# A change to a kernel

A Trainium2 kernel in raw Bass. Each change is traced through the code before it is run; then its result is given, and at the end why.

## The inputs

From the reference program:

~~~python
kernel_name = 'mk_xattn_seq_d1_seqx_r2_d8e81a'
~~~

The reference program's inputs, by name, type and shape:

~~~text
x: float32 [32, 512, 512]
ctx_1024: float32 [32, 77, 512]
mask_BxS2_ik0: int32 [32, 77]
L0_xattn_edge_fea: float32 [1]
L0_xattn_wq: float32 [512, 512]
L0_xattn_bq: float32 [512]
L0_xattn_wk: float32 [512, 512]
L0_xattn_bk: float32 [512]
L0_xattn_wv: float32 [512, 512]
L0_xattn_bv: float32 [512]
L0_xattn_gamma: float32 [512]
L0_xattn_beta: float32 [512]
~~~

## The kernel

This version passes the check below. Parts that the changes do not touch are left out, as marked.

~~~python
from contextlib import ExitStack
import concourse.bass as bass
from concourse import mybir
F32 = mybir.dt.float32
F32R = mybir.dt.float32r
I32 = mybir.dt.int32
ALU = mybir.AluOpType
ACT = mybir.ActivationFunctionType
AX = mybir.AxisListType
P = 128
HEADS = 16
PAD = float(-2**32 + 1)
LN_EPS = 1e-5
BANK = 512
DMA = 16
def at_least(eng, sem, value):
    if isinstance(value, int) and value <= 0:
        return
    eng.wait_ge(sem, value)
def xattn(nc, x, xT, ctxT, mask, wqT, bq, wkT, bk, wvT, bv, gamma, beta, out):
    B, T, D = x.shape
    S = mask.shape[2]
    DH = D // HEADS
    KC = D // P
    NG = D // P
# ... lines 26 to 33 left out
    CB = 8
    KDMA = 3 * HG * DMA
    QDMA = 3 * DMA
    CR = CB * S
    CHUNKS = B // CB
# ... lines 39 to 44 left out
    VT = -(-CR // P)
    LATE = 3
    v_n = [min(P, CR - P * j) for j in range(VT)]
# ... lines 48 to 61 left out
    with ExitStack() as whole:
# ... lines 63 to 72 left out
        xT_raw = sb(whole, "xT_raw", [P, KC, T], F32)
# ... lines 74 to 84 left out
        keep_v = sb(whole, "keep_v", [P, VT, HEADS], F32)
# ... lines 86 to 90 left out
        q_moved = [sem(f"q_moved_{i}") for i in range(2)]
        x_hi_ready = sem("x_hi_ready")
        x_lo_ready = sem("x_lo_ready")
# ... lines 94 to 111 left out
        ones_set = sem("ones_set")
# ... lines 113 to 117 left out
        ctx_hi_ready = sem("ctx_hi_ready")
        ctx_lo_ready = sem("ctx_lo_ready")
# ... lines 120 to 126 left out
        k_copied = sem("k_copied")
        v_done = sem("v_done")
        v_biased = sem("v_biased")
        v_copied = sem("v_copied")
        k_stored = [sem(f"k_stored_{i}") for i in range(2)]
        v_stored = sem("v_stored")
        with ExitStack() as one:
# ... lines 134 to 145 left out
            v_out = sb(one, "v_out", [P, VT, HEADS, VW], F32)
# ... lines 147 to 161 left out
            def first_stage_of_sync(sp):
# ... lines 163 to 173 left out
                def load(c):
                    sp.wait_ge(ctx_hi_ready, c)
                    sp.wait_ge(ctx_lo_ready, c)
                    sp.dma_start(ctx_raw[:], ctx_src[:, :, c, :]).then_inc(ctx_loaded, DMA)
                def store_keys(c, half):
                    sp.wait_ge(k_copied, c * 2 * NG + (half + 1) * NG)
                    sp.dma_start(k_dram[c * CB + half * HB:c * CB + half * HB + HB
                                        ].rearrange("b p w m s -> p b (w m s)"),
                                 k_out[:, half * HB:half * HB + HB, :, :, :].bitcast(F32).rearrange(
                                     "p b w m s -> p b (w m s)")
                                 ).then_inc(k_stored[half], DMA)
# ... lines 185 to 201 left out
                def store_values(c, first, end):
                    for j in range(first, end):
                        sp.wait_ge(v_copied, c * VT + j + 1)
                        sp.dma_start(v_dram[c * CR + P * j:c * CR + P * j + v_n[j], :],
                                     v_out[0:v_n[j], j, :, :].rearrange("p h w -> p (h w)")
                                     ).then_inc(v_stored, DMA)
# ... lines 208 to 212 left out
                for c in range(CHUNKS):
                    if c + 2 < CHUNKS:
                        load(c + 2)
                    if c == 3:
                        sp.wait_ge(x_hi_ready, KC)
                        sp.wait_ge(x_lo_ready, KC)
# ... lines 219 to 224 left out
                    if c == 1:
                        sp.wait_ge(k_stored[0], DMA)
                        load_keys(0)
                    store_values(c, 0, 3 if c < CHUNKS - 1 else LATE)
                    store_keys(c, 1)
                    if c < CHUNKS - 1:
                        store_values(c, 3, VT)
            def first_stage_of_gpsimd(pool):
# ... lines 233 to 242 left out
                def centre_keys(c, half):
                    for m in range(NG):
                        n = (2 * c + half) * NG + m
# ... lines 246 to 253 left out
                def keep_values(c):
                    if c == 0:
                        pool.wait_ge(keep_v_ready, VT)
                        for j in range(VT):
                            pool.tensor_copy(v_out[0:v_n[j], j, :, DH], keep_v[0:v_n[j], j, :]).then_inc(ones_set, 1)
                        pool.wait_ge(ones_set, VT)
                    for j in range(VT if c < CHUNKS - 1 else LATE):
                        n = v_n[j]
                        pool.wait_ge(v_biased, c * VT + j + 1)
# ... lines 263 to 265 left out
                    if c == CHUNKS - 1:
                        for k in range(2, KC):
                            pool.wait_ge(x_hi_ready, KC + k + 1)
                            pool.tensor_tensor(x_lo1[:, k, :], xT_raw[:, k, :], x_hi1[:, k, :], ALU.subtract
                                               ).then_inc(x_lo_ready, 1)
                for c in range(CHUNKS):
# ... lines 272 to 277 left out
                    if c == 2:
                        pool.wait_ge(x_hi_ready, KC)
                        for k in range(KC):
                            pool.tensor_tensor(x_lo0[:, k, :], xT_raw[:, k, :], x_hi0[:, k, :], ALU.subtract
                                               ).then_inc(x_lo_ready, 1)
# ... lines 283 to 285 left out
                pool.wait_ge(x_lo_ready, 2 * KC)
            def first_stage_of_scalar(act):
                def high(c):
                    act.wait_ge(ctx_loaded, (c + 1) * DMA)
                    at_least(act, k_done, (c - 1) * 2 * NG)
                    at_least(act, v_done, (c - 1) * VT)
                    first = HR if c == 0 else 0
                    act.copy(ctx_hi[c % 2][:, :, first:CR], ctx_raw[:, :, first:CR]).then_inc(ctx_hi_ready, 1)
                def keys(c, half):
                    at_least(act, k_stored[half], DMA * c)
                    for m in range(NG):
                        n = (2 * c + half) * NG + m
# ... lines 298 to 300 left out
                        act.copy(k_out[:, half * HB:half * HB + HB, 0, m, :],
                                 k_part[:, n % KS, :, :, :].rearrange("p c i s -> p (c i) s")
                                 ).then_inc(k_hi_copied, 1)
                def move_first_half():
                    act.wait_ge(q_hi_ready, 4)
                    act.dma_start(q_a[QW:P, 0:2, :].bitcast(F32), q_a[0:DH, 0:2, :].bitcast(F32)).then_inc(q_moved[0], DMA)
                    act.dma_start(q_c[QW:P, 0:2, :].bitcast(F32), q_a[DH:2 * DH, 0:2, :].bitcast(F32)).then_inc(q_moved[0], DMA)
                    act.dma_start(q_b[0:DH, 0:2, :].bitcast(F32), q_b[QW:P, 0:2, :].bitcast(F32)).then_inc(q_moved[0], DMA)
# ... lines 309 to 323 left out
                for c in range(CHUNKS):
                    if c == 0:
                        keys(0, 0)
                    if c > 0 and c + 1 < CHUNKS:
                        high(c + 1)
                    if c == 0:
                        act.wait_ge(keep_turned, 1)
                        for j in range(VT):
# ... lines 332 to 339 left out
                    if c == 1:
                        for k in range(KC):
                            act.wait_ge(xT_loaded[k], DMA)
                            act.copy(x_hi0[:, k, :], xT_raw[:, k, :]).then_inc(x_hi_ready, 1)
                act.wait_ge(k_done, 2 * NG * CHUNKS)
                for k in range(KC):
                    act.wait_ge(xT_loaded[k], 2 * DMA)
                    act.copy(x_hi1[:, k, :], xT_raw[:, k, :]).then_inc(x_hi_ready, 1)
# ... lines 348 to 356 left out
            def first_stage_of_vector(dve):
                def low(c):
                    first = HR if c == 0 else 0
                    dve.wait_ge(ctx_hi_ready, c + 1)
                    dve.tensor_tensor(ctx_lo[c % 2][:, :, first:CR], ctx_raw[:, :, first:CR],
                                      ctx_hi[c % 2][:, :, first:CR], ALU.subtract).then_inc(ctx_lo_ready, 1)
                def centre_of_keys(n):
                    c, half, m = n // (2 * NG), n // NG % 2, n % NG
                    slot = n % KS
                    dve.wait_ge(k_done, n + 1)
                    at_least(dve, k_copied, n + 1 - KS)
# ... lines 368 to 380 left out
                def low_keys_out(n):
                    c, half, m = n // (2 * NG), n // NG % 2, n % NG
                    at_least(dve, k_stored[half], DMA * c)
                    dve.wait_ge(k_hi_copied, n + 1)
                    dve.tensor_tensor(k_out[:, half * HB:half * HB + HB, 1, m, :],
                                      k_part[:, n % KS, :, :, :].rearrange("p c i s -> p (c i) s"),
                                      k_out[:, half * HB:half * HB + HB, 0, m, :], ALU.subtract
                                      ).then_inc(k_copied, 1)
                def keys(c, half):
                    first = 2 * c * NG
                    for n in range(first + half * NG, first + half * NG + NG):
# ... lines 392 to 394 left out
                        if half == 1:
                            low_keys_out(n - NG)
                def bias_values(c, j):
                    n = v_n[j]
                    dve.wait_ge(v_done, c * VT + j + 1)
                    dve.tensor_tensor(v_out[0:n, j, :, 0:DH],
                                      v_ps[(c * VT + j) % 4][0:n, :].rearrange("p (h w) -> p h w", h=HEADS),
                                      bv_all[0:n, :].rearrange("p (h w) -> p h w", h=HEADS),
                                      ALU.add).then_inc(v_biased, 1)
# ... lines 404 to 412 left out
                def values(c):
                    at_least(dve, v_stored, DMA * VT * c)
                    for j in range(VT if c < CHUNKS - 1 else LATE):
# ... lines 416 to 418 left out
                    if c < CHUNKS - 1:
                        return
                    for j in range(LATE, NG):
                        low_keys_out(2 * c * NG + NG + j)
                    for k in range(2):
                        dve.wait_ge(x_hi_ready, KC + k + 1)
                        dve.tensor_tensor(x_lo1[:, k, :], xT_raw[:, k, :], x_hi1[:, k, :], ALU.subtract
                                          ).then_inc(x_lo_ready, 1)
                    for g in range(2):
                        first_low(g)
                def first_chunk():
# ... lines 430 to 441 left out
                    bias_values(0, VT - 1)
# ... lines 443 to 477 left out
                for c in range(CHUNKS):
# ... lines 479 to 483 left out
                    if c + 1 < CHUNKS:
# ... lines 485 to 488 left out
            def first_stage_of_tensor(pe):
                terms = [(0, 1), (1, 0), (0, 0)]
                def key_products(c, half, m, k):
                    ctx_part = (ctx_hi[c % 2], ctx_lo[c % 2])
                    for n, (a, b) in enumerate(terms):
                        mm = pe.matmul(k_ps[m][:, 0:HR], (wk_hi, wk_lo)[a][:, k, P * m:P * m + P],
                                       ctx_part[b][:, k, half * HR:half * HR + HR],
# ... lines 496 to 498 left out
                def turn_keep():
                    pe.wait_ge(ident_set, 1)
                    pe.wait_ge(rows_step, 3)
                    for j in range(VT):
# ... lines 503 to 506 left out
                def first_queries(g):
                    pe.wait_ge(wq_hi_ready, 1)
                    pe.wait_ge(wq_lo_ready, 1)
                    pe.wait_ge(x_hi_ready, KC)
                    pe.wait_ge(x_lo_ready, KC)
                    pe.wait_ge(k_masked, 2 * NG * CHUNKS)
# ... lines 513 to 523 left out
                for c in range(CHUNKS):
                    pe.wait_ge(ctx_hi_ready, c + 1)
                    pe.wait_ge(ctx_lo_ready, c + 1)
                    for half in range(1 if c == 0 else 0, 2):
                        for m in range(NG):
                            pe.wait_ge(k_masked, (2 * c + half - 1) * NG + m + 1)
                            for k in range(KC):
                                key_products(c, half, m, k)
# ... lines 532 to 535 left out
                    for j in range(VT if c < CHUNKS - 1 else LATE):
                        if (c, j) == (0, 3):
                            pe.wait_ge(keep_v_ready, VT)
                        at_least(pe, v_biased, c * VT + j - 3)
                        for k in range(KC):
                            for n, (a, b) in enumerate(terms):
                                mm = pe.matmul(v_ps[(c * VT + j) % 4][0:v_n[j], :],
# ... lines 543 to 545 left out
                        mm.then_inc(v_done, 1)
# ... lines 547 to 587 left out
        with ExitStack() as two:
# ... lines 589 to 604 left out
            v_late = sb(two, "v_late", [P, VT - LATE, HEADS, VW], F32)
# ... lines 606 to 618 left out
            def real(b):
                return not isinstance(b, int) or 0 <= b < B
            TURNS_AHEAD = ([], [], [2], [])
            TURNS_BEHIND = ([0], [1], [3], [4])
            def is_last(b):
                return isinstance(b, int) and b == B - 1
# ... lines 625 to 644 left out
            def q_of_step(s):
                half, u = (s + 2) // 4, (s + 2) % 4
                return (half + 1) // 2, (0 if half == 1 else 2) + u // 2, u % 2
            def in_phase_one(b):
                return isinstance(b, int) and b == 0
            def drained_in_phase_one(b, g):
                return isinstance(b, int) and b == 0 and g < NG - 1
            def split_in_phase_one(b):
                return isinstance(b, int) and b <= 1
            def steps(eng, body):
                for a in range(-1, 4):
                    body(a, a % 2)
                with eng.Fori(2, B // 2 - 1) as pair:
                    body(pair * 2, 0)
                    body(pair * 2 + 1, 1)
                for a in range(B - 2, B):
                    body(a, a % 2)
            block = two.enter_context(nc.Block())
            @block.sync
            def _(sp):
                first_stage_of_sync(sp)
                def load_v(b, h):
                    if v_buffer(b, h) < 2:
                        at_least(sp, pv_done, b * 8 + (4 * h - 4))
                    if isinstance(b, int) and b == 0:
                        sp.wait_ge(zeros_set, 3)
                    for i, row, hd, key, n in pieces:
                        col = (hd - first_head[i]) * VW
                        sp.dma_start(v_tiles[v_buffer(b, h)][row:row + n, i, col:col + VW],
                                     v_rows[b, key:key + n, HH * h + hd, :]).then_inc(v_loaded[v_buffer(b, h)], DMA)
                def store(b, t, par):
                    if is_last(b):
                        sp.wait_ge(last_ready if t > 0 else first_ready, max(t, 1))
                    else:
                        sp.wait_ge(out_ready, pool_rows(b, t))
                    sp.dma_start(out[b, P * t:P * t + P, :], y[par][:, t, :]).then_inc(out_stored[par], DMA)
                def load_keys(b, par):
                    at_least(sp, scores_done, b * 8 - 8)
                    if isinstance(b, int) and b == 1:
                        sp.wait_ge(keys_zeroed, 2)
                    for ac in range(2):
                        for h in range(3):
                            rows = slice(DH * h, DH * h + DH)
                            sp.dma_start(k_ac[par][rows, ac, :, h, 0:S].bitcast(F32), k_dram[b, rows, 0, :, :]
                                         ).then_inc(k_loaded[par], DMA)
                        rows = slice(DH * ac, DH * ac + DH)
                        sp.dma_start(k_ac[par][QW:P, ac, :, ac, 0:S].bitcast(F32), k_dram[b, rows, 1, :, :]
                                     ).then_inc(k_loaded[par], DMA)
                    for q in range(2):
                        sp.dma_start(k_b[par][DH * q:DH * q + DH, :, 1, 0:S].bitcast(F32), k_dram[b, QW:P, 0, :, :]
                                     ).then_inc(k_loaded[par], DMA)
                        rows = slice(DH * (q + 2), DH * (q + 2) + DH)
                        sp.dma_start(k_b[par][rows, :, q, 0:S].bitcast(F32), k_dram[b, rows, 1, :, :]
                                     ).then_inc(k_loaded[par], DMA)
# ... lines 699 to 712 stand in the diff
                        at_least(sp, x_hi_ready, a * 4 + 8)
                        at_least(sp, x_lo_ready, a * 4 + 8)
                        for k in range(KC):
                            sp.dma_start(xT_raw[:, k, :], xT[a + 2, P * k:P * k + P, :]).then_inc(xT_loaded[k], DMA)
                    if real(a - 1):
                        load_v(a - 1, 1)
                    if isinstance(a, int) and a == 1:
                        for j in range(LATE, VT):
                            sp.wait_ge(v_copied, VT * CHUNKS - (VT - j) + 1)
                            row = (CHUNKS - 1) * CR + P * j
                            sp.dma_start(v_dram[row:row + v_n[j], :],
                                         v_late[0:v_n[j], j - LATE, :, :].rearrange("p h w -> p (h w)")
                                         ).then_inc(v_stored, DMA)
                    if isinstance(a, int) and a == 2:
                        sp.wait_ge(v_stored, DMA * VT * CHUNKS)
                    if real(a - 1):
                        at_least(sp, resid_done, a * 4 - 4)
                        sp.dma_start(x_rows[:], x[a - 1].rearrange("(t p) d -> p t d", p=P)
                                     ).then_inc(x_loaded, DMA)
                    if real(a + 1) and not in_phase_one(a + 1) and not keys_first:
                        load_keys(a + 1, 1 - par)
                    if real(a - 3):
                        store(a - 3, 1, 1 - par)
                        store(a - 3, 2, 1 - par)
                        store(a - 3, 3, 1 - par)
                    if real(a):
                        load_v(a, 0)
                    if real(a - 2):
                        store(a - 2, 0, par)
                    if is_last(a):
                        sp.wait_ge(x_lo_ready, B * KC)
                        sp.dma_start(xT_raw[:], x[LAST].rearrange("(t p) d -> p t d", p=P)
                                     ).then_inc(x_last_loaded, DMA)
                        load_v(a, 1)
                steps(sp, step)
                for t in range(1, TT):
                    store(LAST - 2, t, LAST_PAR)
                for t in range(TT - 1):
                    store(LAST - 1, t, 1 - LAST_PAR)
                for t in range(TT):
                    store(LAST, t, LAST_PAR)
                store(LAST - 1, TT - 1, 1 - LAST_PAR)
                for par in range(2):
                    sp.wait_ge(out_stored[par], DMA * TT * B // 2)
            @block.tensor
            def _(pe):
                first_stage_of_tensor(pe)
                terms = [(0, 1), (1, 0), (0, 0)]
                def q_half(b, g, part, par, turn_between):
                    if part == 0:
                        pe.wait_ge(x_hi_ready, b * 4 + 4)
                        pe.wait_ge(x_lo_ready, b * 4 + 4)
# ... lines 765 to 777 left out
                def late_values(j, part):
                    if j > LATE:
                        pe.wait_ge(v_biased, VT * CHUNKS - (VT - j))
# ... lines 781 to 785 left out
                    if part == 1:
                        mm.then_inc(v_done, 1)
                def scores(b, h, t, par):
                    pe.wait_ge(q_hi_ready, b * 8 + (4 * h + 4))
                    pe.wait_ge(q_lo_ready, b * 8 + (4 * h + 4))
                    pe.wait_ge(q_moved[h], (b + 1) * QDMA)
# ... lines 792 to 817 left out
                    for i in range(NT):
                        w = tile_rows[i]
                        bank = tail_turn_rest(t)[0:w, 0:P] if i == NT - 1 else tail_turn_bank(t)[0:w, P * i:P * i + P]
                        mm = pe.transpose(bank, probs[1][:, t, P * i:P * i + w], ident[:, :])
                    mm.then_inc(tail_turned, 1)
                def product(b, h, t):
                    if is_last(b) and h == 1:
                        pe.wait_ge(tail_pt_ready, 2 * t + 2)
                    else:
                        pe.wait_ge(pt_ready, b * (2 * NT) + (NT * h + NT))
                    if v_buffer(b, h) == 2:
                        pe.wait_ge(v_loaded[2], DMA * len(pieces))
                    else:
                        pe.wait_ge(v_loaded[h], (b + 1) * (DMA * len(pieces)))
                    if is_last(b):
                        u = 4 * h + t
                        if u > 0:
                            pe.wait_ge(attn_ready, b * 8 + (u - 1))
                    else:
                        if isinstance(b, int) and b == 0 and h == 0 and t == 0:
                            pe.wait_ge(v_biased, VT * CHUNKS)
                        at_least(pe, attn_ready, b * 8 + (4 * h + t))
                    for i in range(NT):
                        w, col = tile_rows[i], first_head[i] * VW
                        mm = pe.matmul(bank_of(b, t)[:, col:col + tile_cols[i]],
                                       pt_of(b, h)[0:w, i, P * t:P * t + P],
                                       v_tiles[v_buffer(b, h)][0:w, i, 0:tile_cols[i]], start=(i == 0),
                                       stop=(i == NT - 1), skip_group_check=True)
                    mm.then_inc(pv_done, 1)
                def step(a, par):
                    for s in range(8):
                        h, t = s // 4, s % 4
                        ahead, g, part = q_of_step(s)
                        between = [(a - 1 + h, 1 - h, i) for i in TURNS_AHEAD[t]] if real(a - 1 + h) else []
                        if real(a + ahead) and not in_phase_one(a + ahead):
                            q_half(a + ahead, g, part, (par + ahead) % 2, between)
                            between = []
                        for i in between:
                            turn(*i)
                        if real(a):
                            scores(a, h, t, par)
                        if isinstance(a, int) and a == 0:
                            if s in LATE_STEPS:
                                u = LATE_STEPS.index(s)
                                late_values(LATE + u // 2, u % 2)
                        if real(a - 1 + h):
                            for i in TURNS_BEHIND[t]:
# ... lines 865 to 871 stand in the diff
                tail_turn(1)
                product(LAST, 0, 1)
                product(LAST, 0, 2)
                product(LAST, 0, 3)
                tail_turn(2)
                product(LAST, 1, 0)
                tail_turn(3)
                for t in range(1, TT):
                    product(LAST, 1, t)
            @block.vector
            def _(dve):
                first_stage_of_vector(dve)
                def o_heads(b, t):
                    return bank_of(b, t)[:, 0:HH * VW].rearrange("p (h w) -> p h w", w=VW)
                def invert_sums(b, h, t):
                    u = 4 * h + t
                    dve.wait_ge(pv_done, b * 8 + (u + 1))
                    dve.reciprocal(inv_sum[:, u, :], o_heads(b, t)[:, :, DH]).then_inc(inv_ready, 1)
                def scale_attn(b, h, t, par):
                    u = 4 * h + t
                    dve.wait_ge(inv_ready, b * 8 + (u + 1))
                    if h == 0:
                        at_least(dve, scaled, b * 4 + (t - 7))
                    dve.tensor_tensor(attn[par][:, t, HH * DH * h:HH * DH * (h + 1)].rearrange(
                                          "p (h w) -> p h w", w=DH),
                                      o_heads(b, t)[:, :, 0:DH],
                                      inv_sum[:, u, :].unsqueeze(2).broadcast_to([P, HH, DH]),
                                      ALU.mult).then_inc(attn_ready, 1)
                def row_stats(b, t, par):
                    dve.wait_ge(resid_done, b * 4 + (t + 1))
                    dve.bn_stats(stats[:, t, :], attn[par][:, t, :]).then_inc(stats_done, 1)
                def mean_and_var(b, t):
                    dve.bn_aggr(meanvar[:, t, :], stats[:, t, :]).then_inc(meanvar_done, 1)
                def row_factors(b):
                    dve.wait_ge(meanvar_done, b * 4 + 4)
                    at_least(dve, normed, b * 4)
                    dve.tensor_scalar(var_eps[:], meanvar[:, :, 1], LN_EPS, None, ALU.add
                                      ).then_inc(var_ready, 1)
                    dve.tensor_scalar(neg_mean[:], meanvar[:, :, 0], -1.0, None, ALU.mult
                                      ).then_inc(var_ready, 1)
                def read_out(b, h, t, par):
                    invert_sums(b, h, t)
                    scale_attn(b, h, t, par)
                def add_last_row(t):
                    dve.wait_ge(attn_ready, LAST * 8 + (5 + t))
                    dve.wait_ge(x_in_bank, t + 1)
                    dve.tensor_tensor(attn[LAST_PAR][:, t, :], attn[LAST_PAR][:, t, :], x_bank(t), ALU.add
# ... lines 919 to 950 left out
                    dve.wait_ge(scores_done, b * 8 + (u + 1))
                    dve.tensor_reduce(row_max[:, u, :].rearrange("p (j h) -> p j h", j=2), score_heads(t),
                                      AX.X, ALU.max).then_inc(max_ready, 1)
                def subtract_max(b, h, t):
                    u = 4 * h + t
                    dve.wait_ge(max_ready, b * 8 + (u + 1))
                    if t == 0:
                        at_least(dve, turned, b * (2 * NT) + (NT * h - NT))
                    dve.tensor_tensor(probs[h][:, t, :].rearrange("p (j h s) -> p j h s", j=2, s=S), score_heads(t),
                                      row_max[:, u, :].rearrange("p (j h) -> p j h", j=2).unsqueeze(3).broadcast_to(
                                          [P, 2, HG, S]), ALU.subtract).then_inc(shifted, 1)
                def step(a, par):
                    for s in range(8):
                        h, t = s // 4, s % 4
                        last = None
                        if s == 0 and real(a - 2):
                            last = (a - 2, 1, 3)
                        if s > 0 and real(a - 1):
                            last = (a - 1, (s - 1) // 4, (s - 1) % 4)
                        if last is not None:
                            invert_sums(*last)
                        if last is not None:
                            scale_attn(*last, par if s == 0 else 1 - par)
                        if s % 2 == 0:
                            ahead, g, part = q_of_step((s - 1) % 8)
                            behind = a - 1 if s == 0 else a
                            if real(behind + ahead) and not drained_in_phase_one(behind + ahead, g):
                                q_low(behind + ahead, g)
                        rows = None
                        if real(a - 2) and s < 2:
                            rows = (a - 2, 2 + s)
                            row_stats(*rows, par)
                        if real(a - 1) and s >= 6 and not is_last(a):
                            rows = (a - 1, s - 6)
                            row_stats(*rows, 1 - par)
                        if rows is not None:
                            dve.wait_ge(stats_done, rows[0] * 4 + (rows[1] + 1))
                        if real(a):
                            maximum(a, h, t)
                        if rows is not None:
                            mean_and_var(*rows)
                        if real(a):
                            subtract_max(a, h, t)
                        if s == 1 and real(a - 2) and not is_last(a):
                            row_factors(a - 2)
                        if isinstance(a, int) and a == 0 and s in LATE_STEPS[1::2]:
# ... lines 997 to 1003 stand in the diff
                                              ALU.add).then_inc(v_biased, 1)
                        if s >= 6 and is_last(a):
                            tail_stats(a - 1, s - 6, 1 - par)
                steps(dve, step)
                read_out(LAST - 1, 1, 3, 1 - LAST_PAR)
                read_out(LAST, 0, 0, LAST_PAR)
                read_out(LAST, 0, 1, LAST_PAR)
                tail_stats(LAST - 1, 2, 1 - LAST_PAR)
                read_out(LAST, 0, 2, LAST_PAR)
                tail_stats(LAST - 1, 3, 1 - LAST_PAR)
                read_out(LAST, 0, 3, LAST_PAR)
                for t in range(TT):
                    read_out(LAST, 1, t, LAST_PAR)
                    add_last_row(t)
                    tail_stats(LAST, t, LAST_PAR)
                for t in range(TT):
                    times_gamma(t)
                for t in range(1, TT):
                    plus_beta(t)
            @block.gpsimd
            def _(pool):
                first_stage_of_gpsimd(pool)
                def add_rows(b, t, par):
                    pool.wait_ge(attn_ready, b * 8 + (5 + t))
                    pool.wait_ge(x_loaded, b * DMA + DMA)
                    pool.tensor_tensor(attn[par][:, t, :], attn[par][:, t, :], x_rows[:, t, :], ALU.add
                                       ).then_inc(resid_done, 1)
                def scale_rows(b, t, par):
                    if t == 0 and (isinstance(b, int) and b == 0):
                        pool.wait_ge(scale_loaded, 2 * DMA)
                    pool.wait_ge(normed, b * 4 + (t + 1))
                    if t == 0:
                        at_least(pool, out_stored[par], b * (DMA * TT // 2) - par * (DMA * TT // 2))
                    pool.tensor_tensor(y[par][:, t, :], attn[par][:, t, :], gamma_all[:], ALU.mult
                                       ).then_inc(scaled, 1)
                    pool.wait_ge(scaled, pool_rows(b, t))
                    pool.tensor_tensor(y[par][:, t, :], y[par][:, t, :], beta_all[:], ALU.add).then_inc(out_ready, 1)
                def row_factors(b):
                    pool.wait_ge(var_ready, b * 2 + 2)
# ... lines 1043 to 1057 stand in the diff
                pool.memset(minus_half[:], -0.5).then_inc(half_set, 1)
                for j in range(LATE, VT):
                    pool.tensor_copy(v_late[0:v_n[j], j - LATE, :, DH], keep_v[0:v_n[j], j, :]).then_inc(ones_set, 1)
                pool.wait_ge(half_set, 1)
                def split_x(b, k, par):
                    pool.wait_ge(x_hi_ready, b * 4 + (k + 1))
                    pool.tensor_tensor(x_lo[par][:, k, :], xT_raw[:, k, :], x_hi[par][:, k, :], ALU.subtract
                                      ).then_inc(x_lo_ready, 1)
                def tail_factors(b, lo, hi, n):
                    pool.wait_ge(meanvar_done, b * 4 + hi)
                    pool.wait_ge(normed, b * 4 - 4 + hi)
                    pool.tensor_scalar(var_eps[:, lo:hi], meanvar[:, lo:hi, 1], LN_EPS, None, ALU.add
                                       ).then_inc(tail_var, 1)
                    pool.tensor_scalar(neg_mean[:, lo:hi], meanvar[:, lo:hi, 0], -1.0, None, ALU.mult
                                       ).then_inc(tail_var, 1)
                    pool.wait_ge(tail_var, 2 * n)
                    pool.tensor_tensor(rstd[:, lo:hi], var_eps[:, lo:hi], minus_half[:, lo:hi], ALU.pow
                                       ).then_inc(tail_rstd, 1)
                    pool.wait_ge(tail_rstd, n)
                    pool.tensor_tensor(shift[:, lo:hi], neg_mean[:, lo:hi], rstd[:, lo:hi], ALU.mult
                                       ).then_inc(tail_shift, 1)
                def last_factors():
                    pool.wait_ge(meanvar_done, LAST * 4 + TT)
                    pool.wait_ge(normed, LAST * 4)
                    pool.tensor_scalar(var_eps[:, 0:TT], meanvar[:, 0:TT, 1], LN_EPS, None, ALU.add
                                       ).then_inc(tail_var, 1)
                    pool.wait_ge(tail_var, 9)
                    pool.tensor_tensor(rstd[:, 0:TT], var_eps[:, 0:TT], minus_half[:, 0:TT], ALU.pow
                                       ).then_inc(tail_rstd, 1)
                def step(a, par):
                    for s in range(8):
                        if s == 0 and real(a - 2):
                            add_rows(a - 2, 3, par)
                        if s >= 5 and real(a - 1):
                            add_rows(a - 1, s - 5, 1 - par)
                        for k in range(KC):
                            if X_STEPS[k] == s and real(a + 2) and not split_in_phase_one(a + 2):
                                split_x(a + 2, k, par)
                        if isinstance(a, int) and a == 0 and s in LATE_COPIES:
                            j = LATE + LATE_COPIES.index(s)
                            n = v_n[j]
                            pool.wait_ge(ones_set, 2 * VT - LATE)
                            pool.wait_ge(v_biased, VT * CHUNKS - (VT - j) + 1)
                            pool.tensor_tensor(v_late[0:n, j - LATE, :, 0:DH], v_late[0:n, j - LATE, :, 0:DH],
                                               keep_v[0:n, j, :].unsqueeze(2).broadcast_to([n, HEADS, DH]),
                                               ALU.mult).then_inc(v_copied, 1)
                        if s == 2 and real(a - 2) and not is_last(a):
# ... lines 1105 to 1137 left out
            def _(act):
# ... lines 1139 to 1142 left out
                def high_x(b, k, par):
# ... lines 1144 to 1146 left out
                    if k == 2:
                        at_least(act, q_done, b * 4 - 4)
                    act.copy(x_hi[par][:, k, :], xT_raw[:, k, :]).then_inc(x_hi_ready, 1)
                def high_q(b, g):
                    act.wait_ge(q_done, b * 4 + (g + 1))
                    if g == 0:
                        at_least(act, scores_done, b * 8 - 4)
                    if g == 2:
                        at_least(act, scores_done, b * 8)
                    act.activation(q_a[0:QW, g, :], q_bank(b, g)[0:QW, :], ACT.Identity, bias=bq_col[0:QW, g:g + 1]
                                   ).then_inc(q_hi_ready, 1)
                    act.activation(q_b[P // 2:P, g, :], q_bank(b, g)[P // 2:P, :], ACT.Identity,
                                   bias=bq_col[P // 2:P, g:g + 1]).then_inc(q_hi_ready, 1)
                def move_q(b, h):
                    act.wait_ge(q_hi_ready, b * 8 + (4 * h + 4))
                    g = slice(2 * h, 2 * h + 2)
                    act.dma_start(q_a[QW:P, g, :].bitcast(F32), q_a[0:DH, g, :].bitcast(F32)).then_inc(q_moved[h], DMA)
                    act.dma_start(q_c[QW:P, g, :].bitcast(F32), q_a[DH:2 * DH, g, :].bitcast(F32)
                                  ).then_inc(q_moved[h], DMA)
                    act.dma_start(q_b[0:DH, g, :].bitcast(F32), q_b[QW:P, g, :].bitcast(F32)).then_inc(q_moved[h], DMA)
                def copy_pt(b, h, i):
                    act.wait_ge(turned, b * (2 * NT) + (NT * h + i + 1))
                    w = tile_rows[i]
                    act.copy(pt[h][0:w, i, :], t_ps[0:w, :]).then_inc(pt_ready, 1)
                def copy_tail(t):
                    act.wait_ge(tail_turned, t + 1)
                    act.copy(pt_tail[:, 0:NT - 1, P * t:P * t + P],
                             tail_turn_bank(t).rearrange("p (i q) -> p i q", q=P)).then_inc(tail_pt_ready, 1)
                    w = tile_rows[NT - 1]
                    act.copy(pt_tail[0:w, NT - 1, P * t:P * t + P], tail_turn_rest(t)[0:w, 0:P]
                             ).then_inc(tail_pt_ready, 1)
                def x_into_bank(t):
                    act.wait_ge(x_last_loaded, DMA)
                    act.wait_ge(tail_pt_ready, 2 * (t // 2) + 4)
                    act.copy(x_bank(t), xT_raw[:, t, :]).then_inc(x_in_bank, 1)
                def norm(b, t, par):
                    if isinstance(b, int) and LAST - 2 <= b < LAST:
                        act.wait_ge(tail_shift, 2 * (b - LAST + 2) + t // 2 + 1)
                    elif is_last(b):
                        act.wait_ge(tail_shift, t + 5)
                    else:
                        act.wait_ge(shift_ready, b + 1)
                    act.activation(attn[par][:, t, :], attn[par][:, t, :], ACT.Identity,
                                   bias=shift[:, t:t + 1], scale=rstd[:, t:t + 1]).then_inc(normed, 1)
                def step(a, par):
                    for s in range(8):
                        h, t = s // 4, s % 4
# ... lines 1194 to 1202 stand in the diff
                        if s == 0:
                            if real(a - 1):
                                exponent(a - 1, 1, 3)
                        elif real(a):
                            exponent(a, (s - 1) // 4, (s - 1) % 4)
                        if is_last(a) and 2 <= s < 6:
                            norm(a - 2, s - 2, par)
                        for k in range(KC):
                            if X_STEPS[k] == s and real(a + 2) and not split_in_phase_one(a + 2):
                                high_x(a + 2, k, par)
                        if s in (6, 7) and real(a - 2) and not is_last(a):
                            norm(a - 2, s - 4 if is_last(a + 1) else s - 5, par)
                        ahead, g, part = q_of_step(s)
                        high = part == 1 and real(a + ahead) and not in_phase_one(a + ahead)
                        if high:
                            high_q(a + ahead, g)
                        if real(a - 1 + h):
                            for i in TURNS_BEHIND[t]:
                                copy_pt(a - 1 + h, 1 - h, i)
                        if high and g % 2 == 1:
                            move_q(a + ahead, g // 2)
                        if s == 4 and real(a - 2) and not is_last(a) and not is_last(a + 1):
                            norm(a - 2, 0, par)
                        if is_last(a + 1) and s in (3, 4):
                            norm(a - 2, s - 3, par)
                        if s == 0 and real(a - 3) and not is_last(a):
                            norm(a - 3, TT - 1, 1 - par)
                steps(act, step)
                copy_tail(0)
                exponent(LAST, 1, 3)
                copy_tail(1)
                norm(LAST - 1, 0, 1 - LAST_PAR)
                x_into_bank(0)
                x_into_bank(1)
                copy_tail(2)
                copy_tail(3)
                norm(LAST - 1, 1, 1 - LAST_PAR)
                x_into_bank(2)
                x_into_bank(3)
                norm(LAST - 1, 2, 1 - LAST_PAR)
                norm(LAST - 1, 3, 1 - LAST_PAR)
                act.wait_ge(scale_loaded, 2 * DMA)
                act.wait_ge(tail_pt_ready, 2 * TT)
                act.copy(q_ps[0][:, :], gamma_all[:]).then_inc(gamma_in_bank, 1)
                act.copy(q_ps[1][:, :], beta_all[:]).then_inc(beta_in_bank, 1)
                act.wait_ge(last_scaled, 1)
                act.wait_ge(tail_rstd, 5)
                act.mul(y[LAST_PAR][:, 0, :], y[LAST_PAR][:, 0, :], rstd[:, 0:1]).then_inc(normed, 1)
def kernel(x, ctx_1024, mask_BxS2_ik0, L0_xattn_edge_fea, L0_xattn_wq, L0_xattn_bq, L0_xattn_wk,
# ... lines 1252 to 1256 left out
    B, T, D = x.shape
    S = ctx_1024.shape[1]
# ... lines 1259 to 1286 left out
~~~

## The check

Each version is built for the chip and then run in the instruction-level simulator with its race detector on. The run must end, and the outputs must be finite and agree with the reference within bounds. A version can fail by a data race, a semaphore race, a deadlock, NaN or inf, wrong values, a read of memory that it has not written, or a refusal by the build. The simulator fills memory that was never written with NaN and refuses most reads of bytes that still belong to an earlier tile. The race detector takes semaphore waits and drains, with what follows from them, as order. Queue order serves between TensorE's matmuls and transposes, except in the row-tile case below; on another engine it does not order a compute instruction's write after an earlier compute instruction's read, whatever the distance. It also counts as data races, when nothing orders them, two engines on one PSUM bank and 32-partition quadrant, reads included; two matmuls from different row tiles of one tiling mode into one bank and quadrant; and two Pool instructions in which different Q7 cores both read or both write the same 16 partitions, the cores being counted from each operand's start partition. A wait on an engine's compute instruction covers its earlier compute instructions. Most reads of SBUF or PSUM bytes last written under another tensor's name are refused, padding included.

## Change 1, to the kernel above

~~~diff
--- before.py
+++ after.py
@@ -699,14 +699,9 @@
                 def step(a, par):
                     keys_first = isinstance(a, int) and a == 0
                     if keys_first:
-                        sp.wait_ge(x_hi_ready, 2 * KC)
-                        sp.wait_ge(x_lo_ready, 2 * KC)
                         for k in range(KC):
                             sp.dma_start(xT_raw[:, k, :], xT[2, P * k:P * k + P, :]).then_inc(xT_loaded[k], DMA)
                         load_keys(a + 1, 1 - par)
-                        for half in range(2):
-                            sp.wait_ge(k_stored[half], DMA * CHUNKS)
-                        sp.wait_ge(v_stored, DMA * (VT * CHUNKS - (VT - LATE)))
                         sp.dma_start(gamma_all[:], gamma.partition_broadcast(P)).then_inc(scale_loaded, DMA)
                         sp.dma_start(beta_all[:], beta.partition_broadcast(P)).then_inc(scale_loaded, DMA)
                     if real(a + 2) and not in_phase_one(a + 1) and not keys_first:
@@ -865,7 +860,6 @@
                                 turn(a - 1 + h, 1 - h, i)
                         if real(a - 1):
                             product(a - 1, h, t)
-                pe.wait_ge(v_biased, VT * CHUNKS - (VT - LATE))
                 steps(pe, step)
                 tail_turn(0)
                 product(LAST, 0, 0)
@@ -997,7 +991,6 @@
                             j = LATE + LATE_STEPS.index(s) // 2
                             n = v_n[j]
                             dve.wait_ge(v_done, VT * CHUNKS - (VT - j) + 1)
-                            dve.wait_ge(ones_set, VT + j - LATE + 1)
                             dve.tensor_tensor(v_late[0:n, j - LATE, :, 0:DH],
                                               late_bank(j)[0:n, :].rearrange("p (h w) -> p h w", h=HEADS),
                                               bv_all[0:n, :].rearrange("p (h w) -> p h w", h=HEADS),
@@ -1043,15 +1036,8 @@
                     pool.tensor_tensor(rstd[:], var_eps[:], minus_half[:], ALU.pow).then_inc(rstd_ready, 1)
                     pool.wait_ge(rstd_ready, b + 1)
                     pool.tensor_tensor(shift[:], neg_mean[:], rstd[:], ALU.mult).then_inc(shift_ready, 1)
-                pool.wait_ge(ctx_hi_ready, CHUNKS)
-                pool.wait_ge(ctx_lo_ready, CHUNKS)
                 pool.memset(k_ac[1][:].bitcast(F32), 0.0).then_inc(keys_zeroed, 1)
                 pool.memset(k_b[1][:].bitcast(F32), 0.0).then_inc(keys_zeroed, 1)
-                pool.wait_ge(v_done, VT * (CHUNKS - 1))
-                pool.wait_ge(k_copied, 2 * NG * CHUNKS)
-                for half in range(2):
-                    pool.wait_ge(k_stored[half], DMA * CHUNKS)
-                pool.wait_ge(v_stored, DMA * (VT * CHUNKS - (VT - LATE)))
                 pool.memset(v_tiles[0][:], 0.0).then_inc(zeros_set, 1)
                 pool.memset(v_tiles[1][:], 0.0).then_inc(zeros_set, 1)
                 pool.memset(v_tiles[2][:], 0.0).then_inc(zeros_set, 1)
@@ -1194,9 +1180,6 @@
                         if real(a - 1 + h):
                             for i in TURNS_AHEAD[t]:
                                 copy_pt(a - 1 + h, 1 - h, i)
-                        if s == 4 and isinstance(a, int) and a == 0:
-                            for half in range(2):
-                                act.wait_ge(k_stored[half], DMA * CHUNKS)
                         if s == 0 and isinstance(a, int) and a == 0:
                             high_q(0, NG - 1)
                             move_q(0, 1)
~~~

### Trace

1. The hunks, in order.
   - Hunk 1 (sync, `step(0)`): drops the `x_hi_ready`/`x_lo_ready` waits for 2*KC before the DMA of `xT[2]` into `xT_raw`. It also drops the waits on `k_stored` and `v_stored` before the loads of `gamma_all` and `beta_all`.
   - Hunk 2 (tensor): drops `v_biased >= VT*CHUNKS - (VT - LATE)` before `steps`. It touches the `v_ps` banks.
   - Hunk 3 (vector): drops `ones_set` before the write to `v_late`.
   - Hunk 4 (gpsimd): drops the ctx waits before the memsets of `k_ac[1]` and `k_b[1]`, and the waits on `v_done`, `k_copied`, `k_stored` and `v_stored` before the memsets of `v_tiles`.
   - Hunk 5 (scalar): drops `k_stored >= DMA*CHUNKS` at a=0, s=4.

2. Trips of `step` on sync. For a=-1, `real(a + 2)` is true, but `in_phase_one(a + 1)` tests batch 0 and is true, so nothing is loaded into `xT_raw`. `load_keys(0)` is skipped for the same reason. `real(-1)`, `real(-2)` and the rest are false. So a=-1 issues nothing and adds no wait. At a=0 the `keys_first` branch is the first thing executed, and it now begins with the DMA writes to `xT_raw[:, k, :]`.

3. Does an earlier wait on sync cover the readers of the old `xT_raw`? The readers of batch 1 in that buffer are:
   - scalar: `act.copy(x_hi1[:, k, :], xT_raw[:, k, :])`, k = 0..KC-1, after `act.wait_ge(k_done, 2 * NG * CHUNKS)`;
   - vector: `dve.tensor_tensor(x_lo1[:, k, :], xT_raw[:, k, :], ...)`, k = 0, 1;
   - gpsimd: the same for k = 2..KC-1.

   `xT_raw` is in `whole`, so it is the same storage in both stages and needs no address argument. The c == 3 waits on sync, `x_hi_ready, KC` and `x_lo_ready, KC`, cover only the reads of batch 0.

4. The last printed waits on sync come from chunk CHUNKS-1: `store_values(c, 0, LATE)` waits for `v_copied` up to (CHUNKS-1)*VT + 3, and `store_keys(c, 1)` waits for `k_copied` of 2*NG*CHUNKS.
   - In the vector `values`, the last chunk runs `low_keys_out` for j from LATE to NG-1. Those bring `k_copied` to its end. Only afterwards come `dve.wait_ge(x_hi_ready, KC + k + 1)` and the two reads of `xT_raw`. A wait on `k_copied` covers vector instructions up to the last `low_keys_out`, so not these reads.
   - In gpsimd `keep_values`, the loop over j that feeds `v_copied` precedes the `x_lo1` loop over k = 2..KC-1. A wait on `v_copied` does not cover those reads either.
   - On scalar, `k_hi_copied` is raised in `keys`, before the `x_hi1` copies. No increment that sync sees follows them.

   After the loop, `first_stage_of_sync` ends with `store_keys`; the last chunk does not enter the final `store_values`. Hence, when sync issues the DMA of `xT[2]`, the scalar, vector and gpsimd reads of batch 1 are all unordered with its write.

5. Is this more than a formal gap? Vector raises the last `k_copied` and then still has two subtractions of one 128-row slab each. Sync can pass its wait on that count and issue the store and then the new loads during them. The DMA writes the very bytes being subtracted. Nothing later on sync stands between: the DMA is issued immediately after `store_keys`. The finding is a data race on `xT_raw`, in any size of B and T for which the branch runs.

6. The semaphore `xT_loaded[k]` has a related question. Scalar waits `xT_loaded[k], 2 * DMA` for batch 1, and the third DMA adds another 16 to the same count. Formerly, `x_hi_ready >= 2*KC` put the third DMA after that wait. Now the increments of the second and third DMA could both be in flight, and the Trainium skill's DMA page warns that the count of two DMAs in flight on one semaphore does not say which landed. The batch-1 load on sync stands in left-out lines near c == 3, so it is issued at least a stretch earlier. The wait on scalar needs only `k_done` at its end, while sync must reach `k_copied` at its end. That is later in practice, since low keys are written after the products. The increment arrives only with completed data, after the write itself. This is a second, later fault.

7. `load_keys(1)` at a=0: `k_dram[1]` was stored by chunk 0, half 0, and `sp.wait_ge(k_stored[0], DMA)` at c == 1 covers it. `keys_zeroed >= 2` is still waited. The last chunk's `k_dram` rows lose their explicit store wait before they are read much later. That read comes later than step 4.

8. Tensor: the removed `v_biased` wait guards `v_ps` reads against new writes. At a=-1, `q_of_step` gives `ahead` 0 or 1. Batch 0 is in phase one and is skipped. At a=0, `scores(0, 0, 0)` waits `q_lo_ready >= 4`. In the printed `values`, `first_low(g)` for g = 0, 1 follows the last `bias_values` loop. Its body is left out, so whether it supplies that count is not shown. The suspicion stays weak.

9. Vector `ones_set`: the writes to `v_late` go to columns `0:DH`, the gpsimd copies to column `DH`. These are disjoint, and the product by gpsimd still waits `ones_set, 2 * VT - LATE`. What remains is whether `v_late` lies over a stage-one buffer. The addresses are not printed.

10. Gpsimd: `pool.wait_ge(x_lo_ready, 2 * KC)` stays at the end of stage one. It implies all of `x_hi_ready`, and so `k_done` at its end, hence the ctx waits and `k_copied` (the vector `x_lo1` increments follow `low_keys_out`). What it does not imply is the completion of the last `k_stored` and `v_stored` DMAs, which read `k_out` and `v_out`. `v_out` is in `one`, `v_tiles` in stage two. If they overlap, the memset races with a store in flight. That also lies in the class of data races, and needs addresses that are not shown. The scalar wait on `k_stored` removed by hunk 5 is of the same kind.

11. Weighing: step 4 is certain on the printed lines, in a buffer that does not move, with three engines reading and no path of waits to the DMA that overwrites it. It is met at the start of a=0 on sync. The semaphore ambiguity of step 6 is also real, but its increment comes after the data write. No removed wait can make a deadlock, and no operand changes, so the build accepts the code. The expected first failure is a data race on `xT_raw`.

Verdict before the run: it fails with a data race (chance of passing: 2 in 100).

### Result

The version failed with a data race.

~~~text
RaceCondition: Single-core race (core 0)
WRITE(xT_raw) without proper synchronization with prior op READ(xT_raw) which is DVE instruction #167, but this WRITE is only synchronized with DVE instructions through #166. The current op is SDMA packets on HWDGE queue of SP (qSPDynamicHW) engines 0,1,2,3,4,5,6,7,8,9,10,11,12,13,14,15 (#63 on engine 0).
Prior Instruction I-4421 : DVE TensorTensor wait:S[x_hi_ready]>=5 out=[dt.float32r@x_lo1_set:[[2048, 128], [1, 512]]] in=[dt.float32@xT_raw_set:[[2048, 128], [1, 512]], dt.float32r@x_hi1_set:[[2048, 128], [1, 512]]] op=AluOpType.subtract  update:S[x_lo_ready]++1
Current Instruction I-155 :  SP DMACopy out=[dt.float32@xT_raw_set:[[2048, 128], [1, 512]]] in=[dt.float32@in_xT_set+524288:[[512, 128], [1, 512]]] queue=qSPDynamicHW mode=Copy oob_is_err=True cce_op=AluOpType.bypass single_packet=False ant_dge_precooked=True  update:S[xT_loaded_0]+=16
~~~

## Trying a fix

Step 4 found this fault: DVE #167, the `x_lo1` subtract waiting for `x_hi_ready` 5, reads `xT_raw`, while SP's copy I-155 is ordered only through #166. `x_lo_ready` at `2 * KC` supplies all readers. Sibling losses from steps 7, 9 and 10, the store completions and `ones_set`, are mended too.

~~~diff
--- before.py
+++ after.py
@@ -700,7 +700,11 @@
                     keys_first = isinstance(a, int) and a == 0
                     if keys_first:
+                        sp.wait_ge(x_lo_ready, 2 * KC)
                         for k in range(KC):
                             sp.dma_start(xT_raw[:, k, :], xT[2, P * k:P * k + P, :]).then_inc(xT_loaded[k], DMA)
                         load_keys(a + 1, 1 - par)
+                        for half in range(2):
+                            sp.wait_ge(k_stored[half], DMA * CHUNKS)
+                        sp.wait_ge(v_stored, DMA * (VT * CHUNKS - (VT - LATE)))
                         sp.dma_start(gamma_all[:], gamma.partition_broadcast(P)).then_inc(scale_loaded, DMA)
                         sp.dma_start(beta_all[:], beta.partition_broadcast(P)).then_inc(scale_loaded, DMA)
@@ -992,4 +996,5 @@
                             n = v_n[j]
                             dve.wait_ge(v_done, VT * CHUNKS - (VT - j) + 1)
+                            dve.wait_ge(ones_set, VT + j - LATE + 1)
                             dve.tensor_tensor(v_late[0:n, j - LATE, :, 0:DH],
                                               late_bank(j)[0:n, :].rearrange("p (h w) -> p h w", h=HEADS),
@@ -1039,4 +1044,7 @@
                 pool.memset(k_ac[1][:].bitcast(F32), 0.0).then_inc(keys_zeroed, 1)
                 pool.memset(k_b[1][:].bitcast(F32), 0.0).then_inc(keys_zeroed, 1)
+                for half in range(2):
+                    pool.wait_ge(k_stored[half], DMA * CHUNKS)
+                pool.wait_ge(v_stored, DMA * (VT * CHUNKS - (VT - LATE)))
                 pool.memset(v_tiles[0][:], 0.0).then_inc(zeros_set, 1)
                 pool.memset(v_tiles[1][:], 0.0).then_inc(zeros_set, 1)
@@ -1181,4 +1189,7 @@
                             for i in TURNS_AHEAD[t]:
                                 copy_pt(a - 1 + h, 1 - h, i)
+                        if s == 4 and isinstance(a, int) and a == 0:
+                            for half in range(2):
+                                act.wait_ge(k_stored[half], DMA * CHUNKS)
                         if s == 0 and isinstance(a, int) and a == 0:
                             high_q(0, NG - 1)
~~~

The count `2 * KC` needs both vector and all gpsimd subtractions, and these waited for the scalar copies, so every old reader of `xT_raw` is covered. The store waits order reuse of stage-one buffers and the last `k_dram` rows. The waits on ctx, `v_done`, `k_copied` and `x_hi_ready` stay removed, since `x_lo_ready` implies them. The main risk is the tensor `v_biased` wait, whose cover through `q_lo_ready` likely rests on left-out `first_low`. Chance of passing: 85 in 100.

The patched version passed the check.

The run confirms that the third load of `xT_raw` is now ordered; the patched version was not run on a chip. The wait on `x_lo_ready` cures the fault. Seven of the thirteen removed waits are back, so a little more than half of the change is given up. The restored `ones_set` wait, the scalar and gpsimd store waits and the `v_stored` wait before `gamma_all` rest on addresses not shown. The `k_stored` wait on sync also orders, on printed lines, the stores of the last chunk's `k_dram` rows before `load_keys` reads them. No run tested these waits alone, and they may add more order than needed.

## Why change 1 failed

The check sets the rule that decides the case: a write by another queue must be ordered after an earlier read, here by a semaphore wait that counts the read or something after it. A count raised before the read in its engine's program does not serve.

Before the change, `sp.wait_ge(x_lo_ready, 2 * KC)` protected these lines. Eight increments need the subtractions of both batches, and each subtraction waits for its scalar copy. A chip can be harmed, because nothing stops the DMA from replacing bytes still to be subtracted; chip behaviour was not run.

The trace in hindsight. The verdict before the run was right, and step 4 decided it.

The first result settles the vector read for k = 0. The scalar and gpsimd reads of step 4, the shared count on `xT_loaded[k]` of step 6 and the late `k_dram` reads of step 7 were not run as separate failures. In the patched version the third load follows all batch 1 copies and subtractions, and sync waits for the key stores again before it loads later keys.

The weak suspicion of step 8 is answered for the check: the patched version passes without the tensor wait on `v_biased`, though the lines that would supply its order are left out. It also passes without the gpsimd waits on ctx, `v_done` and `k_copied`; step 10 had derived the cover for ctx and `k_copied`. Whether `v_late` and `v_tiles` lie over stage-one buffers, as steps 9 and 10 ask, stays open, because their waits were restored untested.

To carry over. When waits before a DMA that refills a buffer are removed, list every reader of the old contents on each engine, and check for each whether some wait that the issuing queue still makes is on a count raised by that read, or by a later compute instruction or drain of its engine, directly or through the waits of other engines.
